# First full version of the four-layer graph network kernel: edge sort by source block, one-hot gather and scatter passes, and the node updates between them

A Trainium2 kernel in raw Bass, reviewed for correctness before it was run.

## The reference

~~~python
import numpy as np
import jax
import jax.numpy as jnp
def _softmax(x, axis=-1):
    return jax.nn.softmax(x, axis=axis)
def _gelu(x):
    return jax.nn.gelu(x, approximate=True)
def _silu(x):
    return jax.nn.silu(x)
def _sigmoid(x):
    return jax.nn.sigmoid(x)
def _layernorm(x, axis=-1, eps=1e-05):
    m = jnp.mean(x, axis=axis, keepdims=True)
    v = jnp.var(x, axis=axis, keepdims=True)
    return (x - m) / jnp.sqrt(v + eps)
def _scatter_add(tgt, idx, src, axis=0):
    return tgt.at[idx].add(src)
def _segment_sum(src, seg, n):
    return jax.ops.segment_sum(src, seg, n)
kernel_name = 'mk_gnn_preln_d4_gnn_r8_6945a7'
def setup_inputs(seed: int=0):
    np.random.seed(seed)
    _w = jnp.asarray
    def _rec_inputs():
        import jax
        import jax.numpy as jnp
        _gk = jax.random.key(seed)
        x = -0.0001006 + 1 * jax.random.normal(jax.random.fold_in(_gk, 1), (12500, 48), jnp.float32)
        src = jax.random.randint(jax.random.fold_in(_gk, 2), (400000,), 0, 12500, jnp.int32)
        dst = jax.random.randint(jax.random.fold_in(_gk, 3), (400000,), 0, 12500, jnp.int32)
        _o = jnp.argsort(dst, stable=True)
        src = src[_o]
        dst = dst[_o]
        edge_attr_48 = -4.21973e-05 + 0.999841 * jax.random.normal(jax.random.fold_in(_gk, 12), (400000, 48), jnp.float32)
        edge_weight = jax.random.uniform(jax.random.fold_in(_gk, 14), (400000,), jnp.float32, 0.0, 1)
        return (x, src, dst, edge_attr_48, edge_weight)
    x, src, dst, edge_attr_48, edge_weight = _rec_inputs()
    def _L0_gnn_setup():
        import jax, jax.numpy as jnp
        import numpy as np
        N_NODES = 12500
        N_EDGES = 200000
        D_IN = 48
        D_OUT = 48
        key = jax.random.key(seed)
        k1, k2, k3, k4, k5, k6 = jax.random.split(key, 6)
        inputs = jax.random.normal(k1, (N_NODES, D_IN), dtype=jnp.float32)
        edge_row = jnp.sort(jax.random.randint(k2, (N_EDGES,), 0, N_NODES, dtype=jnp.int64))
        edge_col = jax.random.randint(k3, (N_EDGES,), 0, N_NODES, dtype=jnp.int64)
        edge_val = jax.random.uniform(k4, (N_EDGES,), dtype=jnp.float32)
        std = float(np.sqrt(2.0 / (D_IN + D_OUT)))
        weight = jax.random.normal(k5, (D_IN, D_OUT), dtype=jnp.float32) * std
        bias = jnp.zeros((D_OUT,), dtype=jnp.float32)
        return {'inputs': inputs, 'edge_row': edge_row, 'edge_col': edge_col, 'edge_val': edge_val, 'weight': weight, 'bias': bias}
    _L0_gnn_all = _L0_gnn_setup()
    _L0_gnn_in = {k: v for k, v in _L0_gnn_all.items() if k in ('weight', 'bias')}
    del _L0_gnn_all
    def _L1_gnn_setup():
        import jax, jax.numpy as jnp
        import numpy as np
        N_NODES = 12500
        N_EDGES = 200000
        D_FEAT = 48
        key = jax.random.key(seed)
        k1, k2, k3, k4 = jax.random.split(key, 4)
        node_feat = jax.random.normal(k1, (N_NODES, D_FEAT), dtype=jnp.float32)
        edge_feat = jax.random.normal(k2, (N_EDGES, D_FEAT), dtype=jnp.float32)
        src = jax.random.randint(k3, (N_EDGES,), 0, N_NODES, dtype=jnp.int32)
        dst = jax.random.randint(k4, (N_EDGES,), 0, N_NODES, dtype=jnp.int32)
        eps = jnp.zeros((1,), dtype=jnp.float32)
        return {'node_feat': node_feat, 'edge_feat': edge_feat, 'src': src, 'dst': dst, 'eps': eps}
    _L1_gnn_all = _L1_gnn_setup()
    _L1_gnn_in = {k: v for k, v in _L1_gnn_all.items() if k in ('eps',)}
    del _L1_gnn_all
    def _L2_gnn_setup():
        import jax, jax.numpy as jnp
        import numpy as np
        N_NODES = 12500
        N_EDGES = 200000
        D_FEAT = 48
        N_LAYERS = 2
        key = jax.random.key(seed)
        k1, k2, k3 = jax.random.split(key, 3)
        row = jax.random.randint(k1, (N_EDGES,), 0, N_NODES, dtype=jnp.int32)
        col = jax.random.randint(k2, (N_EDGES,), 0, N_NODES, dtype=jnp.int32)
        x = jax.random.normal(k3, (N_NODES, D_FEAT), dtype=jnp.float32)
        return {'row': row, 'col': col, 'x': x}
    _L2_gnn_all = _L2_gnn_setup()
    _L2_gnn_in = {k: v for k, v in _L2_gnn_all.items() if k in ()}
    del _L2_gnn_all
    def _L3_gnn_setup():
        import jax, jax.numpy as jnp
        import numpy as np
        key = jax.random.key(seed)
        k1, k2 = jax.random.split(key)
        N, C, E = (12500, 48, 200000)
        label_mat = jax.random.uniform(k1, (N, C), dtype=jnp.float32)
        edge_index = jax.random.randint(k2, (2, E), 0, N, dtype=jnp.int64)
        return {'label_mat': label_mat, 'edge_index': edge_index, 'num_nodes': N}
    _L3_gnn_all = _L3_gnn_setup()
    _L3_gnn_in = {k: v for k, v in _L3_gnn_all.items() if k in ()}
    del _L3_gnn_all
    return {'x': x, 'src': src, 'dst': dst, 'edge_attr_48': edge_attr_48, 'edge_weight': edge_weight, 'L0_gnn_weight': _L0_gnn_in['weight'], 'L0_gnn_bias': _L0_gnn_in['bias'], 'L1_gnn_eps': _L1_gnn_in['eps']}
def reference(x, src, dst, edge_attr_48, edge_weight, L0_gnn_weight, L0_gnn_bias, L1_gnn_eps):
    import jax
    import jax.numpy as jnp
    def _L0_gnn_ref(inputs, edge_row, edge_col, edge_val, weight, bias):
        import jax, jax.numpy as jnp
        import numpy as np
        N_NODES = 12500
        N_EDGES = 200000
        D_IN = 48
        D_OUT = 48
        msgs = edge_val[:, None] * inputs[edge_col]
        agg = jax.ops.segment_sum(msgs, edge_row, num_segments=N_NODES)
        return agg @ weight + bias
    def _L1_gnn_ref(node_feat, edge_feat, src, dst, eps):
        import jax, jax.numpy as jnp
        import numpy as np
        N_NODES = 12500
        N_EDGES = 200000
        D_FEAT = 48
        m = jax.nn.relu(node_feat[src] + edge_feat)
        neigh = jax.ops.segment_sum(m, dst, num_segments=N_NODES)
        return (1.0 + eps[0]) * node_feat + neigh
    def _L2_gnn_ref(row, col, x):
        import jax, jax.numpy as jnp
        import numpy as np
        N_NODES = 12500
        N_EDGES = 200000
        D_FEAT = 48
        N_LAYERS = 2
        n = x.shape[0]
        loop = jnp.arange(n, dtype=row.dtype)
        r = jnp.concatenate([row, loop])
        c = jnp.concatenate([col, loop])
        deg = jax.ops.segment_sum(jnp.ones(r.shape, dtype=x.dtype), r, num_segments=n)
        dinv = jnp.where(deg > 0, jax.lax.rsqrt(deg), 0.0)
        w = dinv[r] * dinv[c]
        for _ in range(N_LAYERS):
            x = jax.ops.segment_sum(w[:, None] * x[c], r, num_segments=n)
        return x
    def _L3_gnn_ref(label_mat, edge_index, num_nodes):
        import jax, jax.numpy as jnp
        import numpy as np
        row, col = (edge_index[0], edge_index[1])
        self_loop = jnp.arange(num_nodes, dtype=row.dtype)
        row = jnp.concatenate([row, self_loop])
        col = jnp.concatenate([col, self_loop])
        ones = jnp.ones_like(row, dtype=label_mat.dtype)
        deg = jax.ops.segment_sum(ones, row, num_segments=num_nodes)
        deg_inv_sqrt = jnp.where(deg > 0, jax.lax.rsqrt(deg), 0.0)
        norm = deg_inv_sqrt[row] * deg_inv_sqrt[col]
        msgs = label_mat[row] * norm[:, None]
        out = jax.ops.segment_sum(msgs, col, num_segments=num_nodes)
        return out
    edge_index = jnp.stack([src, dst])
    h = jnp.maximum(_layernorm(x, axis=-1), 0.0)
    x = x + _L0_gnn_ref(h, src, dst, edge_weight, L0_gnn_weight, L0_gnn_bias)
    h = jnp.maximum(_layernorm(x, axis=-1), 0.0)
    x = x + _L1_gnn_ref(h, edge_attr_48, src, dst, L1_gnn_eps)
    h = jnp.maximum(_layernorm(x, axis=-1), 0.0)
    x = x + _L2_gnn_ref(src, dst, h)
    h = jnp.maximum(_layernorm(x, axis=-1), 0.0)
    x = x + _L3_gnn_ref(h, edge_index, 12500)
    return x
_drawn_inputs = setup_inputs
def setup_inputs(seed=0):
    import zlib
    import numpy as np
    out = dict(_drawn_inputs(seed))
    spreads = {'L0_gnn_bias': (0.0, 0.624)}
    factors = {}
    for name, (base, spread) in spreads.items():
        noise = np.random.default_rng([zlib.crc32(name.encode()), seed]).standard_normal(out[name].shape)
        drawn = base * np.exp(spread * noise) if base else spread * noise
        out[name] = jnp.asarray(drawn.astype(out[name].dtype))
    for name, factor in factors.items():
        out[name] = (out[name] * factor).astype(out[name].dtype)
    return out
~~~

## The kernel

A first version; none has passed the check yet.

The kernel keeps node features resident in SBUF and runs all four graph layers in one launch. Edges arrive sorted by `dst`. Layer 0 picks `h[dst]` with one-hot matmuls, ranks every edge by its `src` block with a running count in PSUM, and scatters message records into `recN`, so that sums by `src` can later stream in order. The remaining layers gather node rows from DRAM tables and accumulate per 128-node block with one-hot matmuls; 100 extra tiles cover block boundaries, and a fallback branch re-sorts the edges when `dst` is unsorted.

~~~python
from contextlib import ExitStack
import concourse.bass as bass
from concourse import mybir
F32 = mybir.dt.float32
I32 = mybir.dt.int32
BF16 = mybir.dt.bfloat16
U16 = mybir.dt.uint16
ALU = mybir.AluOpType
ACT = mybir.ActivationFunctionType
AX = mybir.AxisListType.X
N, E, D = 12500, 400000, 48
NB = 98
NP = NB * 128
NT = E // 128
G = 5
L = 5
TL = G * L
MI = NT // TL
NI = MI + 4
NX = NI * TL
RW = 52
BIG = float(2 ** 20)
ER = 125
EC = E // ER
SETUP = ["nxi", "x97", "const", "rsf", "rdf", "vio", "cntS", "cntD", "srow", "p0", "M1", "M0", "ready"]
NODES = ["var0", "H", "deg"] + [f"w{c}" for c in range(25)] + ["var1", "tab1", "var2", "tab2", "tab3", "var3",
                                                               "tab4", "out"]
class Chain:
    def __init__(self, eng, sem, told=None, names=()):
        self.eng, self.sem, self.n, self.told, self.names = eng, sem, 0, told, list(names)
    def mark(self, name):
        assert self.names.pop(0) == name
        self.settle()
        self.eng.sem_inc(self.told, 1)
    def __call__(self, ins):
        self.n += 1
        ins.then_inc(self.sem, 1)
        self.eng.wait_ge(self.sem, self.n)
    def put(self, ins):
        self.n += 1
        ins.then_inc(self.sem, 1)
    def settle(self):
        self.eng.wait_ge(self.sem, self.n)
def build(nc, x, src, dst, ea, ew, weight, bias, eps, out):
    with ExitStack() as ctx:
        def sb(name, shape, dt):
            return ctx.enter_context(nc.sbuf_tensor(name, shape, dt))
        def sem(name):
            return ctx.enter_context(nc.semaphore(name))
        def dram(name, shape, dt):
            return nc.dram_tensor(name, shape, dt, kind="Internal").ap()
        recN = dram("recN", (E, RW), F32)
        recT = dram("recT", (E, RW), F32)
        tab = [None] + [dram(f"tab{k}", (NP, D), F32) for k in range(1, 5)]
        xs = sb("xs", [128, NB * D], F32)
        ha = sb("ha", [128, NB * (D + 1)], F32)
        srcC = sb("srcC", [128, NX], U16)
        dstC = sb("dstC", [128, NX], U16)
        wC = sb("wC", [128, NX], F32)
        locT = sb("locT", [128, NX], BF16)
        P0 = sb("P0", [128, NX], F32)
        P1 = sb("P1", [128, NX], F32)
        P2 = sb("P2", [128, NX], F32)
        baseT = sb("baseT", [128, NX], BF16)
        blkC = sb("blkC", [128, NX], BF16)
        blkJT = sb("blkJT", [1, NX], U16)
        blkJN = sb("blkJN", [1, NX], U16)
        ohf = sb("ohf", [128, L, G * 128], F32)
        ohb = sb("ohb", [128, L, G * 128], BF16)
        rows = sb("rows", [128, L, G * RW], F32)
        gb = sb("gb", [128, L, G * D + 8], F32)
        tmp = sb("tmp", [128, G * NB], F32)
        posi = sb("posi", [128, L, G], I32)
        posr = P0[:, :]
        pen = P1[:, :].bitcast(BF16)[:, 0:NX]
        locN = P1[:, :].bitcast(BF16)[:, NX:2 * NX]
        idxN = P2[:, :].bitcast(U16)[:, 0:NX]
        baseN = P2[:, :].bitcast(BF16)[:, NX:2 * NX]
        oha = gb[:, :, :].bitcast(BF16)
        iof = sb("iof", [128, 128], F32)
        iob = sb("iob", [128, 128], BF16)
        pcol = sb("pcol", [128, 1], F32)
        onf = sb("onf", [128, 128], F32)
        onb = sb("onb", [128, 128], BF16)
        ltb = sb("ltb", [128, 128], BF16)
        utb = sb("utb", [128, 128], BF16)
        idf = sb("idf", [128, 128], F32)
        idb = sb("idb", [128, 128], BF16)
        blkw = sb("blkw", [128, 128], BF16)
        thr = sb("thr", [128, NB], F32)
        j128 = sb("j128", [128, NB], F32)
        cntS = sb("cntS", [128, NB], F32)
        cntD = sb("cntD", [128, NB], F32)
        nxi = sb("nxi", [128, 1], I32)
        nxf = sb("nxf", [128, 1], F32)
        vio = sb("vio", [128, 4], F32)
        flag = sb("flag", [1, 1], I32)
        srow = sb("srow", [128, 2, NB], F32)
        scol = sb("scol", [128, 2], F32)
        sint = sb("sint", [128, NB], I32)
        sfl = sb("sfl", [128, 2, NB], F32)
        eidx = sb("eidx", [128, 2, 100], I32)
        tj = sb("tj", [1, 100], I32)
        st = sb("st", [128, 6, NB], F32)
        dinv = sb("dinv", [128, NB], F32)
        wsb = sb("wsb", [D, D], F32)
        bia = sb("bia", [128, D], F32)
        epc = sb("epc", [128, 1], F32)
        cst = sb("cst", [128, 2], F32)
        pG = [ctx.enter_context(nc.psum_tensor(f"pG{k}", [128, 512], F32)) for k in range(5)]
        pR = ctx.enter_context(nc.psum_tensor("pR", [128, 512], F32))
        pT = [ctx.enter_context(nc.psum_tensor(f"pT{k}", [128, 1024], BF16)) for k in range(2)]
        pA = pG[3:5]
        def pg(g, w):
            return pG[g][:, 0:G * w]
        LAG = [1, 3, 2, 2, 2]
        s_ld = [sem(f"s_ld{k}") for k in range(6)]
        s_cr = [sem(f"s_cr{k}") for k in range(L)]
        s_v, s_p, e_v, e_p, s_w = sem("s_v"), sem("s_p"), sem("e_v"), sem("e_p"), sem("s_w")
        c_tr, c_ta, c_vio, c_cnt, c_cd, c_bp, c_bv, s_ac = [sem(f"c_{k}") for k in range(8)]
        n_v, e_n, n_a, n_t, n_s, n_c = [sem(f"n_{k}") for k in range(6)]
        s_fv, s_fd, f_oha, f_r1, f_dv, f_st, f_sc, f_ea, f_ld, f_cp = [sem(f"f_{k}") for k in range(10)]
        b_oha, b_r1, b_dv, b_oh, b_tp, b_ev, b_g, b_msg, b_rc, b_pi = [sem(f"b_{k}") for k in range(10)]
        s_oh, s_mm, s_acc, s_dl, s_m, s_ix = [sem(f"p_{k}") for k in range(6)]
        s_row = [sem(f"s_row{g}") for g in range(L)]
        s_rfx = [sem(f"s_rfx{g}") for g in range(L)]
        s_g = [sem(f"s_g{g}") for g in range(L)]
        s_ea = [sem(f"s_ea{g}") for g in range(L)]
        s_efx = [sem(f"s_efx{g}") for g in range(L)]
        s_tb, s_out = sem("s_tb"), sem("s_out")
        x3 = xs[:, :].rearrange("p (j d) -> p j d", d=D)
        h3 = ha[:, 0:NB * D].rearrange("p (j d) -> p j d", d=D)
        a3 = ha[:, :].rearrange("p (j d) -> p j d", d=D + 1)
        rw4 = rows[:, :, :].rearrange("p l (t c) -> p l t c", c=RW)
        gb4 = gb[:, :, 0:G * D].rearrange("p l (t c) -> p l t c", c=D)
        ohf4 = ohf[:, :, :].rearrange("p l (t c) -> p l t c", c=128)
        ohb4 = ohb[:, :, :].rearrange("p l (t c) -> p l t c", c=128)
        Rsi, Rdi, Rsf = P0[0:ER, 0:EC].bitcast(I32), P1[0:ER, 0:EC].bitcast(I32), P2[0:ER, 0:EC]
        Rdf, Rw = ha[0:ER, 0:EC], ohf[:, :, :].rearrange("p a b -> p (a b)")[0:ER, 0:EC]
        junkA = ohb[:, :, :].rearrange("p a b -> p (a b)")[0:ER, 0:EC]
        junkV = locT[0:ER, 0:EC]
        it128 = P0[0:NB, 0:NT]
        Mb = P1[:, :].bitcast(BF16)[0:NB, 0:NT]
        rowsN = recN.rearrange("(t p) c -> p t c", p=128)
        rowsT = recT.rearrange("(t p) c -> p t c", p=128)
        rowsE = ea.rearrange("(t p) c -> p t c", p=128)
        def bc(ap2, n):
            return ap2.unsqueeze(2).to_broadcast([ap2.shape[0], ap2.shape[1], n])
        def rep(ap2, n):
            return ap2.unsqueeze(1).to_broadcast([ap2.shape[0], n, ap2.shape[1]])
        block = ctx.enter_context(nc.Block())
        def cols(ap, i, g):
            return ap[:, bass.ds(i * TL + g * G, G)]
        def pe_rank0(t, which):
            t.matmul(pR[:, 0:G * NB], onf[0:1, :], rep(srow[0:1, which, :], G), start=True, stop=False,
                     skip_group_check=True)
        def pe_rank1(t, g, n, oha_s, r1):
            t.wait_ge(oha_s, n + 1)
            ins = t.matmul(pR[:, 0:G * NB], ltb[:, :], oha[:, g, 0:G * NB], start=False, stop=False,
                           skip_group_check=True)
            for j in range(G - 1):
                w = G - 1 - j
                ins = t.matmul(pR[:, (j + 1) * NB:G * NB], onb[:, :],
                               rep(oha[:, g, j * NB:(j + 1) * NB], w),
                               start=False, stop=False, skip_group_check=True)
            ins.then_inc(r1, 1)
        def pe_rank2(t, g, n, dv):
            t.wait_ge(dv, n * 2 + 2)
            t.matmul(pR[:, 0:G * NB], utb[:, :], oha[:, g, 0:G * NB], start=False, stop=False,
                     skip_group_check=True)
            for j in range(1, G):
                t.matmul(pR[:, 0:j * NB], onb[:, :], rep(oha[:, g, j * NB:(j + 1) * NB], j),
                         start=False, stop=False, skip_group_check=True)
        def v_oha(v, i, g, oha_s):
            v.tensor_tensor(oha[:, g, 0:G * NB].rearrange("p (t c) -> p t c", c=NB),
                            bc(cols(blkC, i, g), NB), rep(iob[:, 0:NB], G),
                            ALU.is_equal).then_inc(oha_s, 1)
        def v_rank(v, i, g, n, r1, dv):
            v.wait_ge(r1, n + 1)
            v.wait_ge(dv, n * 2 + 1)
            v.tensor_tensor(tmp[:, :], pR[:, 0:G * NB], oha[:, g, 0:G * NB], ALU.mult).then_inc(dv, 1)
            v.wait_ge(dv, n * 2 + 2)
            v.tensor_reduce(cols(posr, i, g), tmp[:, :].rearrange("p (t c) -> p t c", c=NB), AX.X,
                            ALU.add).then_inc(dv, 1)
            v.wait_ge(dv, n * 2 + 3)
        def v_blocks(ch, a):
            ch(ch.eng.tensor_scalar(posr[:, 0:NT], a[:, 0:NT], -63.5, 1.0 / 128, ALU.add, ALU.mult))
            ch(ch.eng.tensor_scalar(blkC[:, 0:NT], posr[:, 0:NT], 8388608.0, -8388608.0, ALU.add, ALU.add))
        mv = {name: k + 1 for k, name in enumerate(SETUP)}
        mn = {name: k + 1 for k, name in enumerate(NODES)}
        NRND = 7
        rounds = [(a, c0, min(4, 25 - c0)) for a in range(3) for c0 in range(0, 25, 4)]
        CH = [(c * 512, min(512, NT - c * 512)) for c in range(NRND)]
        @block.gpsimd
        def _(p):
            ch = Chain(p, s_p, e_p, ["iota", "it128"])
            ch.put(p.iota(iof[:, :], [[1, 128]], base=0, channel_multiplier=0,
                          allow_small_or_imprecise_dtypes=True))
            ch.put(p.iota(pcol[:, :], [[0, 1]], base=0, channel_multiplier=1,
                          allow_small_or_imprecise_dtypes=True))
            ch.mark("iota")
            for g in range(L):
                p.dma_start(rw4[:, g, 0, 0:D], x[0:128, :]).then_inc(s_cr[g], 16)
            p.sem_inc(f_dv, 1)
            p.sem_inc(f_sc, 1)
            p.sem_inc(f_cp, 1)
            p.sem_inc(b_dv, 1)
            p.sem_inc(b_tp, L)
            p.sem_inc(b_g, L)
            p.sem_inc(b_ev, L)
            p.sem_inc(b_msg, L)
            p.sem_inc(s_mm, L)
            p.sem_inc(s_acc, G * L)
            p.wait_ge(s_w, 1)
            fl = p.value_load(flag[0:1, 0:1], min_val=0, max_val=1)
            with p.If(fl):
                with p.Fori(0, MI) as i:
                    for g in range(L):
                        n = i * L + g
                        p.wait_ge(f_st, n * 2 + 2)
                        p.wait_ge(f_ea, n * 16 + 16)
                        for k in range(G):
                            p.indirect_dma_start(recT, bass.IndirectOffsetOnAxis(ap=posi[:, g, k:k + 1], axis=0),
                                                 rows[:, g, k * RW:(k + 1) * RW], None).then_inc(s_fd, 16)
                        p.wait_ge(s_fd, n * 80 + 80)
                        p.sem_inc(f_sc, 1)
            p.wait_ge(e_v, mv["p0"])
            ch(p.iota(it128, [[128, NT]], base=0, channel_multiplier=0,
                      allow_small_or_imprecise_dtypes=True))
            ch.mark("it128")
            with p.Fori(0, NI) as i:
                for g in range(L):
                    n = i * L + g
                    p.wait_ge(b_msg, n + 1 + L)
                    p.wait_ge(b_rc, n + 1)
                    p.wait_ge(b_pi, n + 1)
                    for k in range(G):
                        p.indirect_dma_start(recN, bass.IndirectOffsetOnAxis(ap=posi[:, g, k:k + 1], axis=0),
                                             rows[:, g, k * RW:(k + 1) * RW], None,
                                             bounds_check=E - 1, oob_is_err=False).then_inc(s_cr[g], 16)
            for g in range(L):
                p.wait_ge(s_cr[g], 16 + 80 * NI)
            for i in range(MI, NI):
                for g in range(L):
                    p.wait_ge(s_mm, i * L + g + 1)
                    for k in range(G):
                        c = (i - MI) * TL + g * G + k
                        p.indirect_dma_start(rows[:, g, k * RW:(k + 1) * RW], None, recN,
                                             bass.IndirectOffsetOnAxis(ap=eidx[:, 0, c:c + 1], axis=0)
                                             ).then_inc(s_rfx[g], 16)
            def gather(k, i, g):
                p.wait_ge(s_ix, (i + (k - 1) * NI) * L + g + 1)
                for c in range(G):
                    p.indirect_dma_start(gb[:, g, c * D:(c + 1) * D], None, tab[k],
                                         bass.IndirectOffsetOnAxis(ap=posi[:, g, c:c + 1], axis=0)
                                         ).then_inc(s_g[g], 16)
            def seconds(view, w):
                for i in range(MI, NI):
                    for g in range(L):
                        gather(1, i, g)
                        for k in range(G):
                            c = (i - MI) * TL + g * G + k
                            p.indirect_dma_start(rows[:, g, k * RW:k * RW + w], None, view,
                                                 bass.IndirectOffsetOnAxis(ap=eidx[:, 1, c:c + 1], axis=0)
                                                 ).then_inc(s_efx[g], 16)
            for k in range(1, 5):
                p.wait_ge(s_tb, 16 * k)
                with p.Fori(0, MI if k == 1 else NI) as i:
                    for g in range(L):
                        gather(k, i, g)
                if k == 1:
                    with p.If(fl):
                        seconds(recT, RW)
                    with p.Else():
                        seconds(ea, D)
        @block.vector
        def _(v):
            ch = Chain(v, s_v, e_v, SETUP)
            ch.put(v.memset(nxi[:, :], 2 ** 29))
            ch.mark("nxi")
            ch.put(v.memset(x3[:, NB - 1, :], 0.0))
            ch.mark("x97")
            ch.put(v.memset(onf[:, :], 1.0))
            ch.put(v.memset(onb[:, :], 1.0))
            ch.put(v.memset(cst[:, :], 1e-5))
            ch(v.memset(blkw[:, :], 128.0))
            ch.put(v.memset(blkw[0:1, :], 0.0))
            ch.put(v.memset(cntS[:, :], 0.0))
            ch.put(v.memset(cntD[:, :], -float(EC)))
            ch.put(v.memset(rw4[:, :, :, RW - 1], 0.0))
            v.wait_ge(e_p, 1)
            ch.put(v.tensor_copy(iob[:, :], iof[:, :]))
            ch.put(v.tensor_scalar(idf[:, :], iof[:, :], pcol[:, :], None, ALU.is_equal))
            ch.put(v.tensor_scalar(idb[:, :], iof[:, :], pcol[:, :], None, ALU.is_equal))
            ch.put(v.tensor_scalar(ltb[:, :], iof[:, :], pcol[:, :], None, ALU.is_gt))
            ch.put(v.tensor_scalar(utb[:, :], iof[:, :], pcol[:, :], None, ALU.is_le))
            ch.put(v.tensor_scalar(j128[:, :], iof[:, 0:NB], 128.0, None, ALU.mult))
            ch(v.tensor_scalar(thr[:, :], iof[:, 0:NB], 128.0, -0.5, ALU.mult, ALU.add))
            ch.mark("const")
            v.wait_ge(s_ld[0], 16)
            ch(v.tensor_copy(Rsf, Rsi))
            ch.mark("rsf")
            v.wait_ge(s_ld[1], 32)
            ch.put(v.tensor_copy(nxf[0:ER, :], nxi[0:ER, :]))
            ch(v.tensor_copy(Rdf, Rdi))
            ch.mark("rdf")
            s1 = P1[0:ER, 0:EC - 1]
            ch(v.tensor_tensor(s1, Rdf[:, 0:EC - 1], Rdf[:, 1:EC], ALU.is_gt))
            ch.put(v.tensor_reduce(vio[0:ER, 0:1], s1, AX.X, ALU.add))
            ch(v.tensor_tensor(vio[0:ER, 1:2], Rdf[:, EC - 1:EC], nxf[0:ER, :], ALU.is_gt))
            ch(v.tensor_tensor(vio[0:ER, 2:3], vio[0:ER, 0:1], vio[0:ER, 1:2], ALU.add))
            ch.mark("vio")
            for j in range(1, NB):
                ch(v.tensor_scalar(junkV, Rsf, 128.0 * j, 0.0, ALU.is_lt, ALU.add,
                                   accum_out=cntS[0:ER, j:j + 1]))
            ch.mark("cntS")
            v.wait_ge(c_vio, 1)
            ch(v.tensor_scalar(flag[0:1, 0:1], pG[0][0:1, 0:1], 1.0, None, ALU.min))
            v.wait_ge(c_cd, 1)
            ch(v.tensor_scalar(cntD[0:ER, :], cntD[0:ER, :], 0.5, EC / 2.0, ALU.mult, ALU.add))
            ch.mark("cntD")
            for w in range(2):
                v.wait_ge(c_cnt, w + 1)
                ch.put(v.tensor_copy(srow[:, w, :], pG[1 + w][:, 0:NB]))
                ch(v.tensor_copy(scol[0:NB, w:w + 1], pG[1 + w][0:NB, NB:NB + 1]))
            ch.mark("srow")
            v.sem_inc(s_w, 1)
            v.wait_ge(s_w, 1)
            fl = v.value_load(flag[0:1, 0:1], min_val=0, max_val=1)
            with v.If(fl):
                fc = Chain(v, s_fv)
                v_blocks(fc, dstC)
                with v.Fori(0, MI) as i:
                    for g in range(L):
                        n = i * L + g
                        v_oha(v, i, g, f_oha)
                        v_rank(v, i, g, n, f_r1, f_dv)
                        v.wait_ge(f_sc, n + 1)
                        v.tensor_copy(posi[:, g, :], cols(posr, i, g)).then_inc(f_st, 1)
                with v.Fori(0, MI) as i:
                    for g in range(L):
                        n = i * L + g
                        v.wait_ge(f_ld, n * 16 + 16)
                        v.tensor_copy(cols(srcC, i, g), rw4[:, g, :, 48])
                        v.tensor_copy(cols(dstC, i, g), rw4[:, g, :, 49])
                        v.tensor_copy(cols(wC, i, g), rw4[:, g, :, 50]).then_inc(f_cp, 1)
                        v.wait_ge(f_cp, n + 2)
            ch.mark("p0")
            for w, base, bj in ((1, baseT, blkJT), (0, baseN, blkJN)):
                ch.put(v.tensor_copy(sint[:, :], srow[:, w, :]))
                if w == 1:
                    v.wait_ge(e_p, 2)
                ch(v.tensor_scalar(Mb, it128, scol[0:NB, w:w + 1], None, ALU.is_ge))
                ch.mark(f"M{w}")
                ch(v.tensor_scalar(sint[:, :], sint[:, :], 127, None, ALU.bitwise_and))
                ch(v.tensor_copy(sfl[:, 0, :], sint[:, :]))
                ch(v.tensor_tensor(sfl[:, 1, :], srow[:, w, :], sfl[:, 0, :], ALU.subtract))
                ch(v.tensor_scalar(sfl[:, 1, :], sfl[:, 1, :], float((NT - 1) * 128), None, ALU.min))
                ch.put(v.tensor_scalar(eidx[:, w, 0:NB - 1], sfl[:, 1, 1:NB], pcol[:, :], None, ALU.add))
                ch.put(v.tensor_scalar(eidx[:, w, NB - 1:100], onf[:, 0:101 - NB], 0.0, pcol[:, :], ALU.mult, ALU.add))
                if w == 1:
                    ch.put(v.tensor_scalar(tj[0:1, 0:NB - 1], sfl[0:1, 1, 1:NB], 1.0 / 128, None, ALU.mult))
                ch(v.tensor_scalar(sfl[:, 0, :], sfl[:, 0, :], 0.0, BIG, ALU.is_equal, ALU.mult))
                ch.put(v.tensor_tensor(base[:, NT:NT + NB - 1], sfl[:, 0, 1:NB], j128[:, 1:NB], ALU.max))
                ch.put(v.memset(base[:, NT + NB - 1:NX], BIG))
                for c, (o, m) in enumerate(CH):
                    q = (1 - w) * NRND + c
                    v.wait_ge(c_bp, q + 1)
                    v.tensor_copy(base[:, o:o + m], pA[q % 2][:, 0:m]).then_inc(c_bv, 1)
                v.wait_ge(c_bv, (2 - w) * NRND)
                ch.settle()
                ch(v.tensor_scalar(bj[0:1, :], base[0:1, :], 1.0 / 128, float(NB - 1), ALU.mult, ALU.min))
            ch.put(v.memset(srcC[:, NT + NB - 1:NX], 0))
            ch.put(v.memset(dstC[:, NT + NB - 1:NX], 0))
            ch.put(v.memset(wC[:, NT + NB - 1:NX], 0.0))
            v.wait_ge(c_ta, len(rounds))
            ch.settle()
            with v.Fori(0, NB - 1) as j:
                r = v.value_load(tj[0:1, bass.ds(j, 1)], min_val=0, max_val=NT - 1)
                for a in (srcC, dstC, wC):
                    v.tensor_copy(a[:, bass.ds(j + NT, 1)], a[:, bass.ds(r, 1)])
            ch(v.memset(posr[:, NT + NB - 1:NX], 0.0))
            ch(v.tensor_tensor(locT[:, :], dstC[:, :], baseT[:, :], ALU.subtract))
            ch.put(v.tensor_scalar(pen, locT[:, :], 0.0, BIG, ALU.is_lt, ALU.mult))
            ch(v.tensor_scalar(locN, locT[:, :], 127.5, BIG, ALU.is_gt, ALU.mult))
            ch(v.tensor_tensor(pen, pen, locN, ALU.add))
            v_blocks(ch, srcC)
            for g in range(L):
                v.wait_ge(s_cr[g], 16)
            ch(v.memset(rw4[:, :, :, 48], 1.0))
            ch.mark("ready")
            nch = Chain(v, n_v, e_n, NODES)
            lns = [0]
            def layernorm():
                x_, c_ = nch, st
                x_(v.tensor_reduce(c_[:, 0, :], x3, AX.X, ALU.add))
                x_(v.tensor_scalar(c_[:, 1, :], c_[:, 0, :], 1.0 / D, None, ALU.mult))
                x_(v.tensor_tensor(h3, x3, bc(c_[:, 1, :], D), ALU.subtract))
                sq = ohf[:, :, :].rearrange("p a b -> p (a b)")[:, 0:49 * D].rearrange("p (j d) -> p j d", d=D)
                for b in range(2):
                    x_(v.tensor_tensor(sq, h3[:, b * 49:b * 49 + 49, :], h3[:, b * 49:b * 49 + 49, :], ALU.mult))
                    x_(v.tensor_reduce(c_[:, 2, b * 49:b * 49 + 49], sq, AX.X, ALU.add))
                x_.mark(f"var{lns[0]}")
                lns[0] += 1
                v.wait_ge(n_a, lns[0])
                x_(v.reciprocal(c_[:, 4, :], c_[:, 3, :]))
                x_(v.scalar_tensor_tensor(out=h3, in0=h3, scalar=0.0, in1=bc(c_[:, 4, :], D),
                                          op0=ALU.max, op1=ALU.mult))
            v.wait_ge(s_ld[3], 32)
            layernorm()
            nch.mark("H")
            def messages(i, ranks):
                def msg(g):
                    n = i * L + g
                    v.wait_ge(b_g, n + 1 + L)
                    v.tensor_tensor(rw4[:, g, :, 0:D], pg(g, D).rearrange("p (t c) -> p t c", c=D),
                                    bc(cols(wC, i, g), D), ALU.mult).then_inc(b_msg, 1)
                for g in range(L):
                    n = i * L + g
                    if ranks:
                        v_oha(v, i, g, b_oha)
                    v.wait_ge(b_tp, n + 1)
                    v.tensor_tensor(ohb4[:, g, :, :], rep(iob[:, :], G), bc(cols(locT, i, g), 128),
                                    ALU.is_equal).then_inc(b_oh, 1)
                    if ranks:
                        v_rank(v, i, g, n, b_r1, b_dv)
                    v.wait_ge(s_cr[g], i * 80 + 16)
                    v.tensor_tensor(posi[:, g, :], cols(posr, i, g), cols(pen, i, g), ALU.add).then_inc(b_pi, 1)
                    if g:
                        msg(g - 1)
                msg(L - 1)
            with v.Fori(0, MI) as i:
                messages(i, True)
            with v.Fori(0, NB - 1) as j:
                r = v.value_load(tj[0:1, bass.ds(j, 1)], min_val=0, max_val=NT - 1)
                v.tensor_copy(posr[:, bass.ds(j + NT, 1)], posr[:, bass.ds(r, 1)])
            ch(v.memset(cst[:, 1:2], 0.0))
            with v.Fori(MI, NI) as i:
                messages(i, False)
            def sums(k):
                W = D + 1 if k == 0 else D
                loc = locN if k in (0, 2, 3) else locT[:, :]
                bj = blkJN if k in (0, 2, 3) else blkJT
                def adds(i, g):
                    n = (i + k * NI) * L + g
                    v.load(regs, cols(bj, i, g))
                    js = [v.snap(r, min_val=0, max_val=NB - 1) for r in regs]
                    v.wait_ge(s_mm, n + 1 + L)
                    for c in range(G):
                        v.wait_ge(s_acc, n * G + (G * L + k + 1 + c))
                        a = ha[:, bass.ds(js[c] * W, W)]
                        v.tensor_tensor(a, pg(g, W)[:, c * W:(c + 1) * W], a, ALU.add).then_inc(s_acc, 1)
                def turn(i, second):
                    for g in range(L):
                        n = (i + k * NI) * L + g
                        q = i * L + g
                        v.wait_ge(s_mm, n + 1)
                        if k == 0:
                            if second:
                                v.wait_ge(s_rfx[g], (i - MI) * 80 + 80)
                            else:
                                v.wait_ge(s_row[g], i * 16 + 16)
                            v.tensor_tensor(cols(loc, i, g), rw4[:, g, :, 50], cols(baseN, i, g),
                                            ALU.subtract).then_inc(s_dl, 1)
                            v.tensor_copy(cols(idxN, i, g), rw4[:, g, :, 49])
                            v.wait_ge(s_dl, q + 1)
                        v.tensor_tensor(ohf4[:, g, :, :], rep(iob[:, :], G), bc(cols(loc, i, g), 128),
                                        ALU.is_equal).then_inc(s_oh, 1)
                        if k == 1:
                            v.wait_ge(s_g[g], i * 80 + 80)
                            if second:
                                v.wait_ge(s_efx[g], (i - MI) * 80 + 80)
                            else:
                                v.wait_ge(s_ea[g], i * 16 + 16)
                            v.tensor_tensor(gb4[:, g, :, :], gb4[:, g, :, :], rw4[:, g, :, 0:D],
                                            ALU.add).then_inc(s_m, 1)
                            v.wait_ge(s_m, q * 2 + 1)
                            v.tensor_scalar(gb[:, g, 0:G * D], gb[:, g, 0:G * D], 0.0, None,
                                            ALU.max).then_inc(s_m, 1)
                        if g:
                            adds(i, g - 1)
                    adds(i, L - 1)
                v.sem_inc(s_acc, 1)
                if k < 2:
                    with v.Fori(0, MI) as i:
                        turn(i, False)
                    with v.Fori(MI, NI) as i:
                        turn(i, True)
                else:
                    with v.Fori(0, NI) as i:
                        turn(i, False)
                v.wait_ge(s_acc, G * L + k + 1 + (k + 1) * NI * TL)
            regs = [v.alloc_register(f"jreg{q}") for q in range(G)]
            v.wait_ge(b_g, NI * L + L)
            nch(v.memset(ha[:, :], 0.0))
            sums(0)
            nch(v.tensor_scalar(st[:, 5, :], a3[:, :, D], 1.0, None, ALU.add))
            nch.mark("deg")
            nch(v.tensor_tensor(x3, x3, rep(bia[:, :], NB), ALU.add))
            for c in range(25):
                j0, nj = c * 4, min(4, NB - c * 4)
                v.wait_ge(n_t, 2 * c + 2)
                m = (pA[1], pG[0])[c % 2][:, 0:nj * D].rearrange("p (j d) -> p j d", d=D)
                nch(v.tensor_tensor(x3[:, j0:j0 + nj, :], x3[:, j0:j0 + nj, :], m, ALU.add))
                nch.mark(f"w{c}")
            v.wait_ge(n_s, 1)
            nch(v.reciprocal(dinv[:, :], st[:, 5, :]))
            layernorm()
            nch.mark("tab1")
            v.wait_ge(s_ld[4], 48)
            nch(v.tensor_scalar(epc[:, :], epc[:, :], 1.0, None, ALU.add))
            v.wait_ge(s_tb, 16)
            nch(v.tensor_scalar(h3, h3, epc[:, :], None, ALU.mult))
            sums(1)
            nch(v.tensor_tensor(x3, x3, h3, ALU.add))
            layernorm()
            nch(v.tensor_tensor(h3, h3, bc(dinv[:, :], D), ALU.mult))
            nch.mark("tab2")
            v.wait_ge(s_tb, 32)
            sums(2)
            nch(v.tensor_tensor(h3, h3, bc(dinv[:, :], D), ALU.mult))
            nch(v.tensor_tensor(h3, h3, bc(dinv[:, :], D), ALU.mult))
            nch.mark("tab3")
            v.wait_ge(s_tb, 48)
            sums(3)
            nch(v.tensor_tensor(h3, h3, bc(dinv[:, :], D), ALU.mult))
            nch(v.tensor_tensor(x3, x3, h3, ALU.add))
            layernorm()
            nch(v.tensor_tensor(h3, h3, bc(dinv[:, :], D), ALU.mult))
            nch.mark("tab4")
            v.wait_ge(s_tb, 64)
            sums(4)
            nch(v.tensor_tensor(h3, h3, bc(dinv[:, :], D), ALU.mult))
            nch(v.tensor_tensor(x3, x3, h3, ALU.add))
            nch.mark("out")
        @block.tensor
        def _(t):
            regs = [t.alloc_register(f"preg{q}") for q in range(G)]
            t.wait_ge(e_v, mv["const"])
            for r, (a, c0, w) in enumerate(rounds):
                if c0 == 0:
                    if a < 2:
                        t.wait_ge(e_v, mv[("rsf", "rdf")[a]])
                    else:
                        t.wait_ge(s_ld[2], 16)
                if r >= 2:
                    t.wait_ge(c_ta, r - 1)
                for q in range(w):
                    R = (Rsf, Rdf, Rw)[a][:, (c0 + q) * 128:(c0 + q + 1) * 128]
                    ins = t.transpose(pA[r % 2][:, q * ER:(q + 1) * ER], R, idf[0:ER, 0:ER])
                ins.then_inc(c_tr, 1)
            t.wait_ge(e_v, mv["vio"])
            t.matmul(pG[0][0:1, 0:1], onf[0:ER, 0:1], vio[0:ER, 2:3], start=True, stop=True).then_inc(c_vio, 1)
            for w, (name, cnt) in enumerate((("cntS", cntS), ("cntD", cntD))):
                t.wait_ge(e_v, mv[name])
                t.matmul(pG[1 + w][:, 0:NB], onf[0:ER, :], cnt[0:ER, :], start=True, stop=True)
                t.matmul(pG[1 + w][0:NB, NB:NB + 1], cnt[0:ER, :], onf[0:ER, 0:1],
                         start=True, stop=True).then_inc(c_cnt, 1)
            t.wait_ge(s_w, 1)
            fl = t.value_load(flag[0:1, 0:1], min_val=0, max_val=1)
            with t.If(fl):
                pe_rank0(t, 1)
                with t.Fori(0, MI) as i:
                    for g in range(L):
                        pe_rank1(t, g, i * L + g, f_oha, f_r1)
                        pe_rank2(t, g, i * L + g, f_dv)
            for w in (1, 0):
                t.wait_ge(e_v, mv[f"M{w}"])
                for c, (o, m) in enumerate(CH):
                    q = (1 - w) * NRND + c
                    if q < 2:
                        t.wait_ge(c_ta, len(rounds))
                    else:
                        t.wait_ge(c_bv, q - 1)
                    t.matmul(pA[q % 2][:, 0:m], blkw[0:NB, :], Mb[:, o:o + m], start=True,
                             stop=True).then_inc(c_bp, 1)
            t.wait_ge(e_v, mv["ready"])
            pe_rank0(t, 0)
            t.wait_ge(e_n, mn["H"])
            def messages(i, ranks):
                def picks(g):
                    n = i * L + g
                    t.load(regs, cols(blkJT, i, g))
                    js = [t.snap(r, min_val=0, max_val=NB - 1) for r in regs]
                    t.wait_ge(b_ev, n + 1 + L)
                    t.wait_ge(b_msg, n + 1)
                    for c in range(G):
                        ins = t.matmul(pg(g, D)[:, c * D:(c + 1) * D], ohf4[:, g, c, :],
                                       ha[:, bass.ds(js[c] * D, D)], start=True, stop=True)
                    ins.then_inc(b_g, 1)
                for g in range(L):
                    n = i * L + g
                    if ranks:
                        pe_rank1(t, g, n, b_oha, b_r1)
                    t.wait_ge(b_oh, n + 1)
                    t.wait_ge(b_ev, n + 1 - LAG[g] + L)
                    for c in range(G):
                        ins = t.transpose(pT[g % 2][:, c * 128:(c + 1) * 128], ohb4[:, g, c, :], idb[:, :])
                    ins.then_inc(b_tp, 1)
                    if g:
                        picks(g - 1)
                    if ranks:
                        pe_rank2(t, g, n, b_dv)
                picks(L - 1)
            with t.Fori(0, MI) as i:
                messages(i, True)
            with t.Fori(MI, NI) as i:
                messages(i, False)
            def sums(k):
                W = D + 1 if k == 0 else D
                def turn(i, second):
                    for g in range(L):
                        n = (i + k * NI) * L + g
                        t.wait_ge(s_oh, n + 1)
                        t.wait_ge(s_acc, n * G + G + k + 1)
                        if k == 0:
                            pass
                        elif k == 1:
                            t.wait_ge(s_m, (i * L + g) * 2 + 2)
                        else:
                            t.wait_ge(s_g[g], (i + (k - 1) * NI) * 80 + 80)
                        for c in range(G):
                            r = rw4[:, g, c, 0:W] if k == 0 else gb4[:, g, c, :]
                            ins = t.matmul(pg(g, W)[:, c * W:(c + 1) * W], ohf4[:, g, c, :], r,
                                           start=True, stop=True)
                        ins.then_inc(s_mm, 1)
                with t.Fori(0, NI) as i:
                    turn(i, False)
            sums(0)
            t.wait_ge(e_n, mn["deg"])
            for c in range(25):
                j0, nj = c * 4, min(4, NB - c * 4)
                if c >= 2:
                    t.wait_ge(n_c, c - 1)
                for q in range(nj):
                    ins = t.transpose((pA[0], pR)[c % 2][0:D, q * 128:(q + 1) * 128], a3[:, j0 + q, 0:D], idf[:, :])
                ins.then_inc(n_t, 1)
                t.wait_ge(n_c, c + 1)
                t.wait_ge(s_ld[4], 48)
                if c >= 2:
                    t.wait_ge(e_n, mn[f"w{c - 2}"])
                for q in range(nj):
                    ins = t.matmul((pA[1], pG[0])[c % 2][:, q * D:(q + 1) * D],
                                   ohf[0:D, c % 2, q * 128:(q + 1) * 128], wsb[:, :], start=True, stop=True)
                ins.then_inc(n_t, 1)
            for k in range(1, 5):
                sums(k)
        @block.scalar
        def _(a):
            for r, (m, c0, w) in enumerate(rounds):
                a.wait_ge(c_tr, r + 1)
                o = (srcC, dstC, wC)[m][:, 0:NT].rearrange("p (t c) -> p c t", c=25)[:, c0:c0 + w, :]
                a.copy(o, pA[r % 2][:, 0:w * ER].rearrange("p (c t) -> p c t", t=ER)).then_inc(c_ta, 1)
            a.wait_ge(e_v, mv["rdf"])
            for j in range(1, NB):
                if j > 1:
                    a.wait_ge(s_ac, j - 1)
                a.activation(junkA, Rdf, ACT.Sign, bias=thr[0:ER, j:j + 1], scale=-1.0,
                             accum_out=cntD[0:ER, j:j + 1]).then_inc(s_ac, 1)
            a.wait_ge(s_ac, NB - 1)
            a.sem_inc(c_cd, 1)
            a.wait_ge(s_w, 1)
            fl = a.value_load(flag[0:1, 0:1], min_val=0, max_val=1)
            with a.If(fl):
                a.wait_ge(c_ta, len(rounds))
                with a.Fori(0, MI) as i:
                    for g in range(L):
                        n = i * L + g
                        a.wait_ge(f_sc, n + 1)
                        a.copy(rw4[:, g, :, 48], cols(srcC, i, g))
                        a.copy(rw4[:, g, :, 49], cols(dstC, i, g))
                        a.copy(rw4[:, g, :, 50], cols(wC, i, g)).then_inc(f_st, 1)
            def root(name, k, scale, sem_):
                a.wait_ge(e_n, mn[name])
                a.activation(st[:, 3, :], st[:, 2, :], ACT.Sqrt, bias=cst[:, 0:1], scale=scale).then_inc(sem_, 1)
            root("var0", 0, 1.0 / D, n_a)
            a.wait_ge(e_v, mv["ready"])
            with a.Fori(0, NI) as i:
                for g in range(L):
                    n = i * L + g
                    a.wait_ge(b_tp, n + 1 + L)
                    a.wait_ge(b_g, n + 1)
                    a.copy(ohf[:, g, :], pT[g % 2][:, 0:G * 128]).then_inc(b_ev, 1)
                    a.wait_ge(s_cr[g], i * 80 + 16)
                    a.copy(rw4[:, g, :, 49], cols(dstC, i, g))
                    a.copy(rw4[:, g, :, 50], cols(srcC, i, g)).then_inc(b_rc, 1)
            a.wait_ge(e_n, mn["deg"])
            a.activation(st[:, 5, :], st[:, 5, :], ACT.Sqrt).then_inc(n_s, 1)
            for c in range(25):
                nj = min(4, NB - c * 4)
                a.wait_ge(n_t, 2 * c + 1)
                a.copy(ohf[0:D, c % 2, 0:nj * 128], (pA[0], pR)[c % 2][0:D, 0:nj * 128]).then_inc(n_c, 1)
            root("var1", 1, 1.0 / D, n_a)
            for k in range(1, 5):
                idx = idxN if k in (2, 3) else srcC
                with a.Fori(0, NI) as i:
                    for g in range(L):
                        a.wait_ge(s_mm, (i + k * NI) * L + g + 1)
                        a.copy(posi[:, g, :], cols(idx, i, g)).then_inc(s_ix, 1)
                if k in (1, 3):
                    root(f"var{2 + (k == 3)}", 2, 1.0 / D, n_a)
        @block.sync
        def _(sp):
            sp.dma_start(Rsi, src.rearrange("(p c) -> p c", p=ER)).then_inc(s_ld[0], 16)
            sp.dma_start(Rdi, dst.rearrange("(p c) -> p c", p=ER)).then_inc(s_ld[1], 16)
            sp.wait_ge(e_v, mv["nxi"])
            with nc.allow_non_contiguous_dma(reason="each row's end"):
                sp.dma_start(nxi[0:ER - 1, :], dst.rearrange("(p c) -> p c", p=ER)[1:ER, 0:1]).then_inc(s_ld[1], 16)
            sp.dma_start(Rw, ew.rearrange("(p c) -> p c", p=ER)).then_inc(s_ld[2], 16)
            sp.wait_ge(e_v, mv["x97"])
            sp.dma_start(x3[:, 0:NB - 1, :], x[0:(NB - 1) * 128, :].rearrange("(j p) d -> p j d", p=128)).then_inc(s_ld[3], 16)
            sp.dma_start(x3[0:N - (NB - 1) * 128, NB - 1, :], x[(NB - 1) * 128:N, :]).then_inc(s_ld[3], 16)
            sp.dma_start(wsb[:, :], weight).then_inc(s_ld[4], 16)
            sp.dma_start(bia[:, :], bias.rearrange("(a d) -> a d", a=1).to_broadcast([128, D])).then_inc(s_ld[4], 16)
            sp.dma_start(epc[:, :], eps.rearrange("(a d) -> a d", a=1).to_broadcast([128, 1])).then_inc(s_ld[4], 16)
            sp.wait_ge(s_w, 1)
            fl = sp.value_load(flag[0:1, 0:1], min_val=0, max_val=1)
            with sp.If(fl):
                for g in range(L):
                    sp.wait_ge(s_cr[g], 16)
                with sp.Fori(0, MI) as i:
                    for g in range(L):
                        n = i * L + g
                        sp.wait_ge(f_sc, n + 1)
                        sp.dma_start(rw4[:, g, :, 0:D], rowsE[:, bass.ds(i * TL + g * G, G), :]).then_inc(f_ea, 16)
                        sp.wait_ge(f_ea, n * 16 + 16)
                sp.wait_ge(f_sc, NT // G + 1)
                with sp.Fori(0, MI) as i:
                    for g in range(L):
                        n = i * L + g
                        sp.wait_ge(f_cp, n + 1)
                        sp.dma_start(rw4[:, g, :, :], rowsT[:, bass.ds(i * TL + g * G, G), :]).then_inc(f_ld, 16)
                        sp.wait_ge(f_ld, n * 16 + 16)
            for g in range(L):
                sp.wait_ge(s_cr[g], 16 + 80 * NI)
            with sp.Fori(0, MI) as i:
                for g in range(L):
                    sp.wait_ge(s_mm, i * L + g + 1)
                    sp.dma_start(rw4[:, g, :, :], rowsN[:, bass.ds(i * TL + g * G, G), :]).then_inc(s_row[g], 16)
            def table(k):
                sp.wait_ge(e_n, mn[f"tab{k}"])
                sp.dma_start(tab[k].rearrange("(j p) d -> p j d", p=128), h3).then_inc(s_tb, 16)
            def edges(view):
                with sp.Fori(0, MI) as i:
                    for g in range(L):
                        sp.wait_ge(s_mm, (i + NI) * L + g + 1)
                        sp.dma_start(rw4[:, g, :, 0:D], view[:, bass.ds(i * TL + g * G, G), 0:D]).then_inc(s_ea[g], 16)
            table(1)
            with sp.If(fl):
                edges(rowsT)
            with sp.Else():
                edges(rowsE)
            for k in range(2, 5):
                table(k)
            sp.wait_ge(e_n, mn["out"])
            sp.dma_start(out[0:(NB - 1) * 128, :].rearrange("(j p) d -> p j d", p=128), x3[:, 0:NB - 1, :]).then_inc(s_out, 16)
            sp.dma_start(out[(NB - 1) * 128:N, :], x3[0:N - (NB - 1) * 128, NB - 1, :]).then_inc(s_out, 16)
            sp.wait_ge(s_out, 32)
            sp.wait_ge(s_tb, 64)
_INS = ["x", "src", "dst", "edge_attr_48", "edge_weight", "L0_gnn_weight", "L0_gnn_bias", "L1_gnn_eps"]
def kernel(**inputs):
    import numpy as _np
    import concourse.bacc as _bacc
    from concourse import mybir as _mybir
    from concourse.bass_utils import run_bass_kernel_spmd as _run
    nc = _bacc.Bacc("TRN2", target_bir_lowering=False, num_devices=1)
    arrays, args = {}, []
    for name in _INS:
        a = _np.ascontiguousarray(inputs[name])
        arrays[f"in_{name}_dram"] = a
        args.append(nc.dram_tensor(f"in_{name}_dram", a.shape, _mybir.dt.from_np(a.dtype), kind="ExternalInput").ap())
    args.append(nc.dram_tensor("out_0_dram", (N, D), F32, kind="ExternalOutput").ap())
    build(nc, *args)
    r = _run(nc, [arrays], core_ids=[0])
    return r.results[0]["out_0_dram"]
~~~

## The check

The check is the build for the chip, then a run in the instruction-level simulator with its race detector on. The run must end, and the outputs must be finite and agree with the reference within bounds. The ways it can end:

A. it passes
B. a data race: two accesses to the same memory (SBUF, PSUM or DRAM) that nothing orders, a PSUM bank conflict among them
C. a semaphore race: a wait that different increments can meet, or an increment or clear that is not ordered with a wait and can change what the wait sees
D. deadlock or hang: instructions wait on each other for ever, whether the build finds the cycle, the simulator stops, or the run times out
E. NaN or inf turns up in an output or on the way
F. wrong values: finite, but they differ from the reference by more than the check allows
G. a read of memory that was never written or still holds another tile's data, or an access out of bounds
H. the build refuses the kernel: no space, an operand or instruction that the hardware rules do not allow, or a check of the builder such as low-precision accumulation
I. the chip stops the program with an error

## The review, before the run

**Space.** The SBUF tensors add up to about 173 KiB per partition. PSUM is exactly eight banks: five `pG`, `pR` and two `pT`. Both fit.

**Setup.**
- P0, P1 and P2 each carry several lives. Every handover has a mark or a count: `p0` before `it128`, `c_bp` before `baseN` overwrites `Rsf`, and `c_ta` at 21 before `pA` is reused.
- `dst` is sorted, so `flag` is 0 and the fallback branches are skipped.
- `baseT` and `baseN` hold 128·j with j ≤ 97, or 2^20. Both are exact in bf16.

**Message loop.**
- `pT[g % 2]` with `LAG = [1, 3, 2, 2, 2]` matches the previous user of each bank.
- `b_tp`, `b_g`, `b_ev` and `b_msg` start at L from gpsimd, ahead of any other increment. A wait for `n + 1` on one of them then means "the work of n−L is done".
- `pR` is read between `b_r1` and `b_dv`, and PE adds rank2 only after `n * 2 + 2`.
- No wait cycle was found.

**Sums.**
- `s_acc` starts at 25 plus k+1. Add m waits for 25+k+1+m, and PE's `n * G + G + k + 1` frees the bank used at n−5.
- `s_row`, `s_rfx`, `s_g`, `s_ea` and `s_efx` are per slot and gated by `s_mm`.

**Doubtful place 1: block numbers in `v_blocks`.** The code rounds `(src − 63.5)/128` by adding 8388608.0 and subtracting it again.
- Just below 2^23 the fp32 spacing is 0.5, not 1.
- For `src = 0` the value is −0.49609. The sum 8388607.5039 rounds to 8388607.5, and the result is −0.5.
- The same holds for `src` 0 to 31; from 32 on the result is 0. Larger blocks stay above 2^23 and round correctly.
- `blkC` is bf16 and keeps −0.5, which equals no entry of `iob`. The row of `oha` is then all zero and `posr` becomes 0.

About 400000·32/12500 ≈ 1024 edges are hit, and every one that passes `pen` is scattered to `recN` row 0. One window of 25 tiles (3200 edges) has about eight of them. The scatter loop waits for `b_msg`, `b_rc` and `b_pi`. Only reuse of the same slot is ordered, through `s_cr[g]`. The scatters of other slots, and the five within one slot, are in flight together and write the same DRAM row. The Trainium skill's page on DMA says that two DMAs on one queue or engine are not ordered in their writes.

The second result is a hole. `cntS` counts block 0 correctly at about 4096 edges, but only about 3072 rows get written. Rows near 3072 to 4095 stay NaN, and `sums(0)` reads them. A zero one-hot entry times NaN is NaN, not 0.

**Doubtful place 2: the bias.** `bia` is loaded by a sync DMA that increments `s_ld[4]`. After `nch.mark("deg")` the vector engine runs `v.tensor_tensor(x3, x3, rep(bia[:, :], NB), ALU.add)`.
- The vector engine's only wait on `s_ld[4]` stands later, before `epc`.
- PE waits for 48 inside the weight loop, but it enters that loop only after `deg`, and nothing returns from it before the bias add.
- Vector does wait on later sync DMAs through `s_row`. The same skill page says completion is not FIFO per issuing engine, so that orders nothing here.

This is an unordered write and read, however early the load finishes in practice.

**Other numerics.** Layer norm, degree plus one, the two normalised hops and the last layer match the reference. Padding nodes stay finite. Extra tiles with BIG bases drop out.

**Least trust.** The `recN` scatter fed by `blkC` comes first in time, and the bias read is an independent race after it. If the detector treated one queue as FIFO, the NaN rows of `recN` would still be a fault. The remaining build risk is the register load of U16 indices.

Chances: A 2%, B 57%, C 3%, D 3%, E 14%, F 5%, G 9%, H 6%, I 1%.

Forecast: B

## The result

The version failed with a data race.

~~~text
RaceCondition: Single-core race (core 0)
WRITE(recN) without proper synchronization with prior op WRITE(recN) that updates s_cr0 to 32, but this WRITE only waited on s_cr0 >= 16. Both are SDMA packets (numbered per (queue, engine) ring, over the whole run, in the order their producers registered them): prior is packet #5 on SWDGE queue 0 (qPoolDynamic) engine 6; current is packet #6 on SWDGE queue 0 (qPoolDynamic) engine 13: different SDMA engines of one queue, and nothing but a waited semaphore orders packets across engines. Remedy: wait the earlier DMA's semaphore before issuing the later one, or keep every packet of one destinatio [cut]
Prior Instruction I-278 :  PL DMACopy out=[dt.float32@recN_set:[[52, 400000], [1, 52]]] in=[dt.float32@rows_set:[[1300, 128], [1, 52]], dt.int32@posi_set:[[25, 128], [1, 1]], R[Pool_val_399999_276]] queue=qPoolDynamic mode=Copy oob_is_err=False cce_op=AluOpType.bypass single_packet=False ant_dge_precooked=False  update:S[s_cr0]+=16
Current Instruction I-281 :  PL DMACopy out=[dt.float32@recN_set:[[52, 400000], [1, 52]]] in=[dt.float32@rows_set+52:[[1300, 128], [1, 52]], dt.int32@posi_set+1:[[25, 128], [1, 1]], R[Pool_val_399999_279]] queue=qPoolDynamic mode=Copy oob_is_err=False cce_op=AluOpType.bypass single_packet=False ant_dge_precooked=False  update:S[s_cr0]+=16
~~~

## The repair

A later version passed the same check. Against the failing version:

~~~diff
--- before.py
+++ after.py
@@ -185,7 +185,7 @@
             v.wait_ge(dv, n * 2 + 3)
         def v_blocks(ch, a):
             ch(ch.eng.tensor_scalar(posr[:, 0:NT], a[:, 0:NT], -63.5, 1.0 / 128, ALU.add, ALU.mult))
-            ch(ch.eng.tensor_scalar(blkC[:, 0:NT], posr[:, 0:NT], 8388608.0, -8388608.0, ALU.add, ALU.add))
+            ch(ch.eng.tensor_scalar(blkC[:, 0:NT], posr[:, 0:NT], 12582912.0, -12582912.0, ALU.add, ALU.add))
         mv = {name: k + 1 for k, name in enumerate(SETUP)}
         mn = {name: k + 1 for k, name in enumerate(NODES)}
         NRND = 7
~~~

## Why

**The line.** `v_blocks` turns a node id into a 128-node block number. The first operation computes `(src - 63.5) / 128`. The second adds 8388608.0 and subtracts it again, so that fp32 rounding yields an integer:

`ch(ch.eng.tensor_scalar(blkC[:, 0:NT], posr[:, 0:NT], 8388608.0, -8388608.0, ALU.add, ALU.add))`

8388608 is 2^23. From there up to 2^24 the fp32 spacing is 1, but just below 2^23 it is 0.5. Only block 0 produces negative inputs. For `src = 0` the input is -0.49609375 and the sum is 8388607.50390625. It rounds to 8388607.5, and the subtraction leaves -0.5. All inputs below -0.25, that is `src` 0 to 31, end as -0.5. From `src = 32` on the result is the right block.

**From -0.5 to a shared row.** `blkC` holds -0.5 exactly. `v_oha` compares it with `iob[:, 0:NB]`, whose entries are 0 to 97, so nothing matches and the one-hot row is all zero. `v_rank` multiplies the running counts in `pR` by that row and sums, so `posr` is 0. If `pen` is 0 as well, the record goes to `recN` row 0. The first edge with `src` 32 to 127 also ranks 0, because block 0 starts at 0 and `ltb` counts strictly earlier edges. So row 0 has many writers where the design gives each row one.

**The message.** `s_cr[0]` is 16 after the initial `p.dma_start(rw4[:, g, 0, 0:D], x[0:128, :])`. A scatter that raises it to 32 is therefore trip i = 0, g = 0, k = 0. The current instruction reads `rows_set+52` and `posi_set+1`, which is k = 1. It has only the wait for 16 behind it, so it belongs to the same trip. The five scatters of one slot are issued with no wait between them, which is sound only while their rows differ. Here two packets, on engines 6 and 13, wrote the same bytes.

**The repair.** It changes only the constant, to 12582912 = 1.5 · 2^23. All sums now lie between 2^23 and 2^24, on both sides of the constant, where the spacing is 1. For `src = 0` the sum 12582911.50390625 rounds to 12582912, giving 0. `src = 127` still gives 0 and `src = 128` gives 1. Every edge gets its own rank. An edge in a tile that crosses a block boundary is kept by one copy and sent out of bounds by `pen` in the other.

This is a cure and does not merely silence the check. No wait was added and the scatters remain in flight together, but their rows are disjoint. The later version passes the same check, values included. The change also reaches the fallback's call on `dstC`; with sorted `dst` that branch is not taken.

**Not settled.** The message names neither the row nor the edges. Row 0 follows from the arithmetic. The unwritten rows of block 0, and the NaN they would have brought, were not reached in a run.

## On a chip

Yes: the wrong block numbers do not depend on the checker. By the code, about 1024 edges would be aimed at row 0 and about as many rows of block 0 would never be written, so nodes 0 to 31 would lose all their records but at most one and their sums would be wrong, and the unwritten rows could spoil the rest of block 0; the Trainium skill's page on DMA adds that nothing orders DMAs across the 16 engines, so which record stays in row 0 would be open. No chip run is shown.

## The review in hindsight

The forecast was right, and so was the cause. The deciding step was to put `src = 0` through the rounding: "The sum 8388607.5039 rounds to 8388607.5, and the result is −0.5." From there the review reached the zero one-hot row, `posr` 0 and "the five within one slot, are in flight together", which is the pair in the message. It overlooked that the first properly ranked block 0 edge also lands in row 0.

There is one real flaw. The review called the `bia` read "an independent race" because completion is not FIFO per issuing engine. That code is unchanged in the version that passes. The same DMA page says that an engine's semaphore increment lands only after all earlier writes of that engine. Both the `bia` load and the later `s_row` loads have 128 partitions outermost, so each uses all 16 engines. The vector engine's `v.wait_ge(s_row[g], i * 16 + 16)` in `sums(0)` therefore covers the earlier load. The non-FIFO warning concerns a later DMA on fewer engines, and the review did not count the engines.

## What to carry to other kernels

When a kernel rounds by adding and subtracting a large constant, put the smallest and most negative input through it: at 2^23 the spacing halves just below the constant, while 1.5 · 2^23 keeps it at 1 on both sides. When scatters run in flight together on the strength of unique indices, check the arithmetic that makes them unique, because a value error there can show first as a write race. Before calling a DMA load unordered, check which engines the later DMA of the same queue that is waited on uses: by itself its semaphore says nothing about earlier writes on engines that it leaves out. In new code, wait on the load's own semaphore.
